# A change to a kernel

A Trainium2 kernel in Tile. Each change is traced through the code before it is run; then its result is given, and at the end why.

## The inputs

From the reference program:

~~~python
kernel_name = 'mk_perceiver_d4_seqx_r4_52ba4f'
~~~

The reference program's inputs, by name, type and shape:

~~~text
x: float32 [16, 64, 256]
ctx_1024: float32 [16, 1601, 256]
mask_BxSxS2_bk1: bool [16, 64, 1601]
mask_1xSxS2_ff0: float32 [1, 64, 1601]
L0_attn_wq: float32 [256, 64]
L0_attn_bq: float32 [64]
L0_attn_wqc: float32 [64, 128]
L0_attn_bqc: float32 [128]
L0_attn_wqr: float32 [256, 128]
L0_attn_bqr: float32 [128]
L0_attn_wkv: float32 [256, 64]
L0_attn_bkv: float32 [64]
L0_attn_wkr: float32 [256, 128]
L0_attn_bkr: float32 [128]
L0_attn_wkc: float32 [64, 128]
L0_attn_bkc: float32 [128]
L0_attn_wv: float32 [64, 256]
L0_attn_bv: float32 [256]
L0_attn_wo: float32 [256, 256]
L0_attn_bo: float32 [256]
L0_ffn_Wg: float32 [8, 256]
L0_ffn_W1: float32 [8, 682, 256]
L0_ffn_W2: float32 [8, 682, 256]
L0_ffn_W3: float32 [8, 256, 682]
L1_xattn_Wq: float32 [256, 512]
L1_xattn_Wk: float32 [256, 512]
L1_xattn_Wv: float32 [256, 512]
L1_xattn_Wo: float32 [512, 256]
L1_xattn_bo: float32 [256]
L1_attn_w_qkv: float32 [768, 256]
L1_attn_b_qkv: float32 [768]
L1_attn_w_out: float32 [256, 256]
L1_attn_b_out: float32 [256]
L1_ffn_w1: float32 [1024, 256]
L1_ffn_conv_w: float32 [1024, 1, 3]
L1_ffn_conv_b: float32 [1024]
L1_ffn_w2: float32 [256, 1024]
L2_xattn_kernel_q: float32 [1, 1, 256, 256]
L2_xattn_kernel_k: float32 [1, 1, 256, 256]
L2_xattn_kernel_v: float32 [1, 1, 256, 256]
L2_xattn_bias_q: float32 [256]
L2_xattn_bias_k: float32 [256]
L2_xattn_bias_v: float32 [256]
L2_attn_Wq: float32 [256, 256]
L2_attn_Wk: float32 [256, 256]
L2_attn_Wv: float32 [256, 256]
L2_attn_Wfc: float32 [256, 256]
L2_attn_bfc: float32 [256]
L2_attn_gamma: float32 [256]
L2_attn_beta: float32 [256]
L2_ffn_wg_red: float32 [16, 256]
L2_ffn_wg: float32 [8, 16]
L2_ffn_w1: float32 [8, 256, 1024]
L2_ffn_b1: float32 [8, 1024]
L2_ffn_w2: float32 [8, 1024, 256]
L2_ffn_b2: float32 [8, 256]
L3_attn_cpe1_w: float32 [256, 1, 3]
L3_attn_cpe1_b: float32 [256]
L3_attn_norm1_g: float32 [256]
L3_attn_norm1_b: float32 [256]
L3_attn_in_w: float32 [256, 256]
L3_attn_in_b: float32 [256]
L3_attn_actp_w: float32 [256, 256]
L3_attn_actp_b: float32 [256]
L3_attn_dwc_w: float32 [256, 1, 3]
L3_attn_dwc_b: float32 [256]
L3_attn_qk_w: float32 [256, 512]
L3_attn_qk_b: float32 [512]
L3_attn_lepe_w: float32 [256, 1, 3]
L3_attn_lepe_b: float32 [256]
L3_attn_out_w: float32 [256, 256]
L3_attn_out_b: float32 [256]
L3_attn_cpe2_w: float32 [256, 1, 3]
L3_attn_cpe2_b: float32 [256]
L3_attn_norm2_g: float32 [256]
L3_attn_norm2_b: float32 [256]
L3_attn_fc1_w: float32 [256, 1024]
L3_attn_fc1_b: float32 [1024]
L3_attn_fc2_w: float32 [1024, 256]
L3_attn_fc2_b: float32 [256]
L3_ffn_router_w: float32 [8, 256]
L3_ffn_w1: float32 [8, 256, 1024]
L3_ffn_w2: float32 [8, 1024, 256]
~~~

## The kernel

This version passes the check below. Parts that the changes do not touch are left out, as marked.

~~~python
import math
import numpy as np
import concourse.bass as bass
import concourse.tile as tile
from concourse import mybir
F32 = mybir.dt.float32
U8 = mybir.dt.uint8
U32 = mybir.dt.uint32
AF = mybir.ActivationFunctionType
ALU = mybir.AluOpType
AX = mybir.AxisListType
PSUM = bass.MemoryType.PSUM
P = 128
B, S, D = 16, 64, 256
NT = B * S // P
NTOK = B * S
# ... lines 17 to 23 left out
E = 8
CAP = max(1, int(1.25 * NTOK / E * 2))
SPARE = P
HIDP = 768
# ... lines 28 to 33 left out
def _constants():
    p = np.arange(P)
    cols, at = [], {}
    def put(name, a):
        a = np.asarray(a, np.float64).reshape(P, -1)
        n = sum(c.shape[1] for c in cols)
        at[name] = (n, a.shape[1])
        cols.append(a)
    same = (p[:, None] // S) == (p[None, :] // S)
# ... lines 43 to 51 left out
    put("spare", NTOK + p[:, None])
# ... lines 53 to 70 left out
    return np.ascontiguousarray(np.concatenate(cols, 1).astype(np.float32)), at
# ... lines 72 to 86 left out
def _layout(inp):
# ... lines 88 to 92 left out
    out = {
        "x": np.ascontiguousarray(a["x"].reshape(NTOK, D)),
# ... lines 95 to 119 left out
    def rows(*mats):
        parts = [m.reshape(E, -1, P, m.shape[2]).transpose(0, 2, 1, 3).reshape(E * P, -1) for m in mats]
# ... lines 122 to 126 left out
    out["L0_experts"] = rows(
# ... lines 128 to 130 left out
    out["L2_experts"] = rows(a["L2_ffn_w1"], a["L2_ffn_w2"], a["L2_ffn_b1"].reshape(E, 8 * P, 1))
    out["L3_experts"] = rows(a["L3_ffn_w1"], a["L3_ffn_w2"])
    pv = []
    for name, n in _PVEC:
# ... lines 135 to 141 left out
        assert v.shape == (P, n), (name, v.shape)
        pv.append(v)
# ... lines 144 to 147 left out
class Net:
# ... lines 149 to 162 left out
    def mm(self, out, lhsT, rhs, start=True, stop=True):
        self.pinned(self.nc.tensor.matmul(out, lhsT, rhs, start=start, stop=stop))
    def tr(self, out, in_):
        n = in_.shape[0]
        self.pinned(self.nc.tensor.transpose(out, in_, self.ident[:n, :n]))
    def psum(self, pool, shape, tag):
        return pool.tile(shape, F32, tag=tag, name=tag)
# ... lines 170 to 177 left out
    def load_constants(self, pool):
# ... lines 179 to 183 left out
        self.cst = pool.tile([P, io["cst"].shape[1]], F32, tag="cst", name="cst")
# ... lines 185 to 209 left out
    def slot(self, pool, tag, parts):
# ... lines 211 to 213 left out
        for src in parts:
            k, n = src.shape
            full, rest = divmod(k, P)
            nch = full + (rest > 0)
# ... lines 218 to 222 left out
            if rest:
                self.nc.sync.dma_start(v[:rest, full, :], src[full * P :, :])
            views.append(v)
# ... lines 226 to 234 left out
    def layernorm(self, small, src, out, eps=1e-5):
# ... lines 236 to 263 left out
    def ready_all(self):
# ... lines 265 to 267 left out
        for h in range(2):
# ... lines 269 to 278 left out
            parts.append((mv, rs))
# ... lines 280 to 323 left out
    def norm_T(self, wk, pp, tag):
        xnT = wk.tile([P, 2, NTOK], F32, tag="xnT", name="xnT")
# ... lines 326 to 337 left out
    def project_T(self, ps, w, xT, cols, tok):
        n = w.shape[1]
        for kc in range(n):
            self.mm(ps, w[:, kc, cols], xT[:, kc, tok], kc == 0, kc == n - 1)
    def project_N(self, ps, xT, t, w, cols=slice(None)):
        n = w.shape[1]
        for kc in range(n):
            self.mm(ps, xT[:, kc, t * P : (t + 1) * P], w[:, kc, cols], kc == 0, kc == n - 1)
    def probs_T(self, sp, pst, Sx, bias, scale, total):
        nc = self.nc
        nc.scalar.activation(Sx, Sx, AF.Exp, bias=bias, scale=scale, accum_out=total)
# ... lines 349 to 360 left out
    def L0_xattn(self, _):
        nc, tc = self.nc, self.tc
        with (
            tc.tile_pool(name="l0x", bufs=1) as wk,
            tc.tile_pool(name="l0xm", bufs=4) as small,
        ):
# ... lines 367 to 373 left out
            ):
# ... lines 375 to 379 left out
                def fetch(b):
                    m8 = sp.tile([P, S2], U8, tag="m8", name="m8", bufs=1)
                    nc.sync.dma_start(m8[0:S], self.io["mask0"][b])
                    nc.sync.dma_start(m8[S:P], self.io["mask0"][b])
                    cn, cT = self.load_ctx(b, "ctx_ones")
                    for kc in range(2):
                        state[2 * b + kc] = dict(b=b, kc=kc, cn=cn, cT=cT, m8=m8, S=[])
# ... lines 387 to 399 left out
                def scores(u, c):
# ... lines 401 to 413 left out
                    st["S"].append(Sx)
# ... lines 415 to 439 left out
                def turn(u, c):
                    st = state[u]
                    Sx = st["S"][c]
                    if c == 3:
                        kn = _key_rows(12)
                        ps = self.psum(pst, [P, 4, P], "pst")
                        for j in range(4):
                            self.tr(ps[:kn, j, :], Sx[:, j, 3 * P : 3 * P + kn])
                        st["tail"] = sp.tile([P, 4, P], F32, tag="PTt", name="PTt")
                        self.pinned(nc.scalar.activation(st["tail"][:kn], ps[:kn], AF.Exp))
                    st["PT"] = []
                    for j in range(4):
                        ps = self.psum(pst, [P, 3, P], "pst")
                        for i in range(3):
                            self.tr(ps[:, i, :], Sx[:, j, i * P : (i + 1) * P])
                        PT = sp.tile([P, 3, P], F32, tag="PT", name="PT", bufs=8)
                        self.pinned(nc.scalar.activation(PT, ps, AF.Exp))
                        st["PT"].append(PT)
# ... lines 458 to 501 left out
                fetch(0)
                prepare(0)
                for n in range(N + 9):
                    if n % 8 == 0 and n // 8 + 1 < B:
                        fetch(n // 8 + 1)
# ... lines 507 to 512 left out
                    if 0 <= n - 5 < N:
                        turn(*divmod(n - 5, 4))
# ... lines 515 to 525 left out
    def L1_xattn(self, w):
        nc, tc = self.nc, self.tc
        Wq, WkT, Wv, Wo = w
        HD, G, LAG = 64, 2, 16
        pin = self.pinned
        with (
            tc.tile_pool(name="l1x", bufs=1) as wk,
            tc.tile_pool(name="l1xm", bufs=4) as small,
        ):
            qT = wk.tile([P, 4, NTOK], F32, tag="qT", name="qT")
# ... lines 536 to 552 left out
            ):
                self.fixed = True
                qk, cT, cn, top, low, acc, Z, ZT = {}, {}, {}, {}, {}, {}, {}, {}
                tiles, oT = {}, {}
# ... lines 557 to 571 left out
                def scores(b, kt):
# ... lines 573 to 579 left out
                    st = tiles[b, kt] = ring.tile([P, 512], F32, tag="st", name="st")
# ... lines 581 to 586 left out
                def turn(b):
                    ps = self.psum(pst, [P, 4, P], "pst")
                    for g in range(4):
                        self.tr(ps[:, g, :], top[b][:, g * P : (g + 1) * P])
                    nm = small.tile([P, 4], F32, tag="nm", name="nm")
                    pin(nc.vector.tensor_reduce(nm, ps, AX.X, ALU.max, negate=True))
                    top[b] = sp.tile([P, 4, P], F32, tag="diag", name="diag", bufs=1)
                    pin(nc.vector.tensor_tensor(
                        top[b], self.ident.unsqueeze(1).to_broadcast([P, 4, P]),
                        nm.unsqueeze(2).to_broadcast([P, 4, P]), ALU.mult,
                    ))
# ... lines 598 to 602 left out
                def lower(b, kt):
                    kn = _key_rows(kt)
                    st = tiles[b, kt][:kn]
                    pin(nc.vector.tensor_tensor(st, st, low[b][:kn], ALU.add))
                    pin(nc.scalar.activation(st, st, AF.Exp, scale=HD**-0.5))
                def values(b, kt):
                    kn = _key_rows(kt)
                    st = tiles.pop((b, kt))
# ... lines 611 to 636 left out
                def heads(b):
                    if b % 2 == 0:
                        oT[b // 2] = sp.tile([P, 4, P], F32, tag="oT", name="oT")
                    po = self.psum(pst, [P, 4, S], "pst")
                    for j in range(4):
                        for c in range(2):
                            for i in range(2):
                                h = 2 * j + i
                                self.mm(
                                    po[i * HD : (i + 1) * HD, j, :],
# ... lines 647 to 649 left out
                    pin(nc.vector.tensor_copy(
                        oT[b // 2][:, :, (b % 2) * S : (b % 2 + 1) * S], po
# ... lines 652 to 658 left out
                def at(t, fn, *args):
                    extra.setdefault(t, []).append((fn, args))
                at(3, self.add_bias, 2)
                for b in range(B):
                    t = NKT * b
                    at(t + NKT, turn, b)
# ... lines 665 to 672 left out
                def fetch(b):
                    (cT[b],) = self.slot(self.stream, "ctxT", (self.io["ctxT"][b],))
# ... lines 675 to 682 left out
                fetch(0)
                for j in range(4):
                    keys(0, j)
                for t in range(NKT * B + LAG + 3):
                    b, kt = divmod(t, NKT)
                    if b + 1 < B and kt == 0:
                        fetch(b + 1)
# ... lines 690 to 704 left out
    def L2_xattn(self, w):
# ... lines 706 to 708 left out
        with (
            tc.tile_pool(name="l2x", bufs=1) as wk,
            tc.tile_pool(name="l2xm", bufs=4) as small,
        ):
            qT = wk.tile([P, 2, NTOK], F32, tag="qT", name="qT")
# ... lines 714 to 725 left out
            with (
# ... lines 727 to 729 left out
                tc.tile_pool(name="l2x_o", bufs=1, space=PSUM) as pso,
            ):
# ... lines 732 to 779 left out
                def outputs(t, two):
                    po = self.psum(pso, [P, D], "pso")
                    for kt in range(NKT):
                        kn = _key_rows(kt)
                        for i, (L, v) in enumerate(two):
                            self.mm(
                                po[i * S : (i + 1) * S, :], L[:kn, kt, :], v[:kn, kt, :],
                                kt == 0, kt == NKT - 1,
                            )
                    nc.vector.scalar_tensor_tensor(
                        self.x[:, t, :], po, 0.0, self.x[:, t, :], ALU.max, ALU.add
# ... lines 791 to 793 left out
                for b in range(B):
# ... lines 795 to 799 left out
                    two.append((logits(b, kT), v))
# ... lines 801 to 804 left out
    def L3_xattn(self, _):
        nc, tc = self.nc, self.tc
        with (
            tc.tile_pool(name="l3x", bufs=1) as wk,
            tc.tile_pool(name="l3xs", bufs=2) as sp,
            tc.tile_pool(name="l3xm", bufs=4) as small,
        ):
            xnT = wk.tile([P, 2, NTOK], F32, tag="xnT", name="xnT")
# ... lines 813 to 902 left out
        py = self.psum(pst, [P, D], "pst")
# ... lines 904 to 918 left out
    def two_values(self, V, t, pp, xT, w, bias):
        n, k = w.shape[1], xT.shape[0]
        bias = bias.rearrange("p (a i f) -> p a i f", i=2, f=16)
        ps = self.psum(pp, [P, 2, 8, 2, 16], "pst")
        for u in range(2):
            for kc in range(n):
                self.mm(
                    ps[:, u].rearrange("p a i f -> p (a i f)"),
                    xT[:, kc, (t + u) * P : (t + u + 1) * P], w[:k, kc, :],
# ... lines 928 to 937 left out
    def L0_attn(self, w):
        nc, tc = self.nc, self.tc
        wq, wkv, wqc, wkc, wqr, wkr, wv, wo = w
        with (
            tc.tile_pool(name="l0a", bufs=1) as wk,
            tc.tile_pool(name="l0am", bufs=4) as small,
            tc.tile_pool(name="l0a_s", bufs=1, space=PSUM) as pss,
        ):
            S4 = self.psum(pss, [P, 4, 2, 2, 2, S], "S4")
            qT = wk.tile([P, 2, NTOK], F32, tag="qT", name="qT")
            k2 = wk.tile([P, 2, 2, NTOK], F32, tag="k2", name="k2")
# ... lines 949 to 953 left out
            ):
# ... lines 955 to 957 left out
                cl = [wn.tile([64, 1, NTOK], F32, tag=f"cl{d}", name="cl") for d in range(2)]
# ... lines 959 to 1021 left out
            ):
# ... lines 1023 to 1048 left out
                def turn(t):
                    Sx = state[t]
                    PT = sp.tile([P, 8, P], F32, tag="PT", name="PT")
                    for g in range(2):
                        ps = self.psum(pst, [P, 4, P], "pst")
                        for i in range(4):
                            self.tr(ps[:, i, :], Sx[:, 4 * g + i, :])
                        self.pinned(nc.scalar.copy(PT[:, 4 * g : 4 * g + 4, :], ps))
                    state[t] = PT
# ... lines 1058 to 1067 left out
                for n in range(NT + 5):
# ... lines 1069 to 1076 left out
                    if 0 <= n - 2 < NT:
                        turn(n - 2)
# ... lines 1079 to 1103 left out
    def elu1_T(self, sp, out, ps, bias, shape):
        nc = self.nc
        e = sp.tile(shape, F32, tag="elu_e", name="elu_e")
# ... lines 1107 to 1113 left out
    def L1_attn(self, w):
# ... lines 1115 to 1117 left out
        with (
            tc.tile_pool(name="l1a", bufs=1) as wk,
            tc.tile_pool(name="l1a_s", bufs=1, space=PSUM) as pss,
        ):
            S4 = self.psum(pss, [P, 4, 2, 2, 2, S], "S4")
            qT = wk.tile([P, 2, NTOK], F32, tag="qT", name="qT")
# ... lines 1124 to 1204 left out
    def L2_attn(self, w):
        nc, tc, pin = self.nc, self.tc, self.pinned
        Wq, Wk, Wv, Wfc = w
        with (
            tc.tile_pool(name="l2a", bufs=1) as wk,
# ... lines 1210 to 1213 left out
            tc.tile_pool(name="l2a_o", bufs=1, space=PSUM) as pso,
        ):
# ... lines 1216 to 1218 left out
            qT = wk.tile([P, 2, NTOK], F32, tag="qT", name="qT")
            kT = wk.tile([P, 2, NTOK], F32, tag="kT", name="kT")
# ... lines 1221 to 1244 left out
            def last(t):
                ps = self.psum(pso, [P, D], "py")
# ... lines 1247 to 1263 left out
            def attend(t):
                rec = small.tile([P, 1], F32, tag="rec", name="rec")
                pin(nc.vector.reciprocal(rec, tot[t]))
                ps = self.psum(pso, [P, D], "av")
# ... lines 1268 to 1282 left out
            def turn(t):
                ps = self.psum(pst, [P, P], "pst")
                self.tr(ps, Sx[t])
                Sx[t] = sp.tile([P, P], F32, tag="PT", name="PT")
                pin(nc.scalar.copy(Sx[t], ps))
# ... lines 1288 to 1292 left out
            for n in range(NT + 5):
                for lag, fn in (
                    (0, scores), (5, last), (4, back), (3, normal), (2, attend), (1, turn),
                    (0, values),
                ):
                    if 0 <= n - lag < NT:
                        fn(n - lag)
            self.fixed = False
    def first_max(self, small, lg, m, oh):
        nc = self.nc
        shape = [P, NT, E]
        nc.vector.tensor_reduce(m, lg, AX.X, ALU.max)
        nc.vector.tensor_tensor(oh, lg, m.to_broadcast(shape), ALU.is_equal)
        nc.vector.scalar_tensor_tensor(
            oh, oh, -float(E), self.c("iota8").unsqueeze(1).to_broadcast(shape), ALU.mult, ALU.add
        )
        lo = small.tile([P, NT, 1], F32, tag="first", name="first", bufs=2)
        nc.vector.tensor_reduce(lo, oh, AX.X, ALU.min)
        nc.vector.tensor_tensor(oh, oh, lo.to_broadcast(shape), ALU.is_equal)
    def top2(self, small, lg):
        nc = self.nc
        oh = small.tile([P, 2 * NT, E], F32, tag="oh", name="oh")
        gate = small.tile([P, 2 * NT], F32, tag="gate", name="gate")
        m = small.tile([P, 2, NT, 1], F32, tag="m", name="m")
        self.first_max(small, lg, m[:, 0], oh[:, :NT, :])
        lg2 = small.tile([P, NT, E], F32, tag="lg2", name="lg2")
        nc.vector.scalar_tensor_tensor(lg2, oh[:, :NT, :], -BIG, lg, ALU.mult, ALU.add)
        self.first_max(small, lg2, m[:, 1], oh[:, NT:, :])
        e2 = small.tile([P, NT], F32, tag="e2", name="e2")
        nc.vector.tensor_tensor(e2, m[:, 1, :, 0], m[:, 0, :, 0], ALU.subtract)
        nc.scalar.activation(e2, e2, AF.Exp)
        g1, g2 = gate[:, :NT], gate[:, NT:]
        nc.vector.tensor_scalar(g1, e2, 1.0, None, ALU.add)
        nc.vector.reciprocal(g1, g1)
        nc.vector.tensor_tensor(g2, e2, g1, ALU.mult)
        return oh, gate
    def places(self, small, pp, oh, K):
        nc = self.nc
        G, pad = K * NT, 8
        flat = oh.rearrange("p g e -> p (g e)")
        ps = self.psum(pp, [P, G, E], "pst")
        self.mm(ps.rearrange("p g e -> p (g e)"), self.c("ones"), flat)
        within = self.psum(pp, [P, G, E], "pst")
        self.mm(within.rearrange("p g e -> p (g e)"), self.c("tri"), flat)
        cum = [small.tile([P, pad + G, E], F32, tag=f"cum{i}", name="cum") for i in range(2)]
        for c in cum:
            nc.vector.memset(c[:, :pad, :], 0.0)
        nc.vector.tensor_copy(cum[0][:, pad:, :], ps)
        step = 1
        while step < G:
            nc.vector.tensor_tensor(
                cum[1][:, pad:, :], cum[0][:, pad:, :], cum[0][:, pad - step : pad - step + G, :],
                ALU.add,
            )
            cum.reverse()
            step *= 2
        place = small.tile([P, G, E], F32, tag="place", name="place")
        nc.vector.tensor_tensor(place, within, cum[0][:, pad - 1 : pad - 1 + G, :], ALU.add)
        return place, cum[0][:, pad + NT - 1, :], cum[0][:, pad + G - 1, :]
    def slots(self, small, pp, oh, gate, place, count, K, tiles):
        nc = self.nc
        G = K * NT
        full = small.tile([P, E, 8], F32, tag="full", name="full")
        nc.vector.tensor_tensor(
            full, count.unsqueeze(2).to_broadcast([P, E, 8]),
            self.c("steps").unsqueeze(1).to_broadcast([P, E, 8]), ALU.is_gt,
        )
        num = small.tile([P, E], F32, tag="num", name="num")
        nc.vector.tensor_reduce(num, full, AX.X, ALU.add)
        before = full
        nc.vector.tensor_tensor(
            before, num.unsqueeze(1).to_broadcast([P, E, E]),
            self.c("below").rearrange("p (a b) -> p a b", b=E), ALU.mult,
        )
        base = small.tile([P, E], F32, tag="base", name="base")
        nc.vector.tensor_reduce(base, before, AX.X, ALU.add)
        end = small.tile([P, E], F32, tag="end", name="end")
        nc.vector.tensor_tensor(end, base, num, ALU.add)
        past = small.tile([P, tiles, E], F32, tag="past", name="past")
        nc.vector.tensor_tensor(
            past, self.c("iota24")[:, :tiles].unsqueeze(2).to_broadcast([P, tiles, E]),
            end.unsqueeze(1).to_broadcast([P, tiles, E]), ALU.is_ge,
        )
        who = small.tile([P, tiles], F32, tag="who", name="who")
# ... lines 1377 to 1382 stand in the diff
        lo = small.tile([P, G], F32, tag="slot", name="slot")
        nc.vector.tensor_reduce(lo, place, AX.X, ALU.add)
        hi = small.tile([P, G], F32, tag="hi", name="hi")
        nc.vector.tensor_scalar(hi, lo, 1.0 / P, -63.5 / P, ALU.mult, ALU.add)
        nc.vector.tensor_scalar(hi, hi, MAGIC, MAGIC, ALU.add, ALU.subtract)
        nc.vector.scalar_tensor_tensor(lo, hi, -float(P), lo, ALU.mult, ALU.add)
        V = small.tile([P, 3, G, tiles], F32, tag="V", name="V")
        shape = [P, G, tiles]
        nc.vector.tensor_tensor(
            V[:, 2], self.c("iota24")[:, :tiles].unsqueeze(1).to_broadcast(shape),
            hi.unsqueeze(2).to_broadcast(shape), ALU.is_equal,
        )
        nc.gpsimd.tensor_tensor(V[:, 1], V[:, 2], gate.unsqueeze(2).to_broadcast(shape), ALU.mult)
        for k in range(K):
            g = slice(k * NT, (k + 1) * NT)
            nc.vector.tensor_tensor(
                V[:, 0, g], V[:, 2, g], self.c("tok").unsqueeze(2).to_broadcast([P, NT, tiles]),
                ALU.mult,
            )
        ps = self.psum(pp, [P, 3, tiles], "pst")
        for g in range(0, G, 4):
            R = small.tile([P, 4, P], F32, tag="R", name="R", bufs=2)
            nc.vector.tensor_tensor(
                R, self.c("iota128").unsqueeze(1).to_broadcast([P, 4, P]),
                lo[:, g : g + 4].unsqueeze(2).to_broadcast([P, 4, P]), ALU.is_equal,
            )
            for i in range(4):
                self.mm(ps, R[:, i, :], V[:, :, g + i, :], g + i == 0, g + i == G - 1)
        spare = self.c("spare")
        none = small.tile([P, tiles], F32, tag="none", name="none")
        nc.vector.tensor_scalar(none, ps[:, 2, :], -1.0, 1.0, ALU.mult, ALU.add)
        nc.vector.tensor_scalar(none, none, spare, None, ALU.mult)
        token = small.tile([P, tiles], U32, tag="token", name="token")
# ... lines 1416 to 1425 stand in the diff
        def fetch(i, rows):
            W = wp.tile([P, width], F32, tag="W", name="W", bufs=3)
            r = nc.values_load(
                rows[0:1, i : i + 1], [mybir.EngineType.SP], min_val=0, max_val=(E - 1) * P
            )
            for o in (slice(0, cols), slice(cols, width)):
                nc.sync.dma_start(W[:, o], self.io[weights][bass.ds(r, P), o])
            return W
        def gather(i):
            xs = sp.tile([P, D], F32, tag="xs", name="xs", bufs=3)
            nc.gpsimd.indirect_dma_start(
                xs, None, xin, bass.IndirectOffsetOnAxis(token[:, i : i + 1], 0),
                bounds_check=NTOK + SPARE - 1,
            )
            return xs
        def turn(xs):
            ps = self.psum(pst, [P, 2, P], "pst")
            for kc in range(2):
                self.tr(ps[:, kc, :], xs[:, kc * P : (kc + 1) * P])
            xT = sp.tile([P, 2, P], F32, tag="xT", name="xT")
            self.evac(xT, ps)
            return xT
        self.fixed = True
        W, xs = {0: fetch(0, rows)}, [gather(0), gather(1)]
# ... lines 1450 to 1463 stand in the diff
            for c in range(n):
                self.mm(po, hT[:, c, :], W2[:, c, :], c == 0, c == n - 1)
            y = sp.tile([P, D], F32, tag="y", name="y")
            nc.vector.tensor_scalar(y, po, share[:, i : i + 1], None, ALU.mult)
            nc.gpsimd.indirect_dma_start(
# ... lines 1469 to 1474 stand in the diff
                self.x[:, t : t + 2, :],
                total[t * P : (t + 2) * P, :].rearrange("(t p) d -> p t d", p=P),
            )
        if name != "l3":
            self.ready_all()
    def gate_logits(self, name, small, pst):
        nc, pin = self.nc, self.pinned
        xin = self.dram.tile([NTOK + SPARE, D], F32, tag=f"{name}i", name=f"{name}i")
        nc.sync.dma_start(
            xin[NTOK:, :].rearrange("p (a d) -> p a d", d=64),
            self.zero.unsqueeze(1).to_broadcast([P, D // 64, 64]),
        )
        lg = small.tile([P, NT, E], F32, tag="lg", name="lg")
        self.fixed = True
        if name == "l2":
            sq = small.tile([E, 16], F32, tag="sq", name="sq")
            nc.vector.tensor_tensor(sq, self.wg2, self.wg2, ALU.mult)
            nr = small.tile([E, 1], F32, tag="nr", name="nr")
            nc.vector.tensor_reduce(nr, sq, AX.X, ALU.add)
            nc.gpsimd.tensor_tensor(nr, nr, self.c("pow")[:E, 1:2], ALU.pow)
            nc.vector.tensor_scalar(nr, nr, 1e-4, None, ALU.max)
            nc.vector.reciprocal(nr, nr)
            wu = small.tile([E, 16], F32, tag="wu", name="wu")
            nc.vector.tensor_scalar(wu, self.wg2, nr, None, ALU.mult)
            ps = self.psum(pst, [P, E], "pst")
            self.tr(ps[:16, :], wu)
            wuT = small.tile([16, E], F32, tag="wuT", name="wuT")
            nc.vector.tensor_copy(wuT, ps[:16, :])
        turned = {}
        def turn(t):
            nc.sync.dma_start(xin[t * P : (t + 1) * P, :], self.xn[:, t, :])
            ps = self.psum(pst, [P, 2, P], "pst")
            for kc in range(2):
                self.tr(ps[:, kc, :], self.xn[:, t, kc * P : (kc + 1) * P])
            turned[t] = small.tile([P, 2, P], F32, tag="gx", name="gx", bufs=2)
            pin(nc.scalar.copy(turned[t], ps))
        def logits(t):
            xT = turned.pop(t)
            ps = self.psum(pst, [P, P], "pst")
            if name == "l2":
                w = self.gates[:, :, 2 * E : 2 * E + 16]
                for kc in range(2):
                    self.mm(ps[:16, :], w[:, kc, :], xT[:, kc, :], kc == 0, kc == 1)
                xr = small.tile([16, P], F32, tag="xr", name="xr", bufs=2)
                pin(nc.vector.tensor_copy(xr, ps[:16, :]))
                turned[t] = xr
                return
            o = 0 if name == "l0" else E
            for kc in range(2):
                self.mm(ps[:, :E], xT[:, kc, :], self.gates[:, kc, o : o + E], kc == 0, kc == 1)
            pin(nc.vector.tensor_copy(lg[:, t, :], ps[:, :E]))
        def reduced(t):
            if name == "l2":
                ps = self.psum(pst, [P, P], "pst")
                self.mm(ps[:, :E], turned.pop(t), wuT)
                pin(nc.vector.tensor_copy(lg[:, t, :], ps[:, :E]))
        for t in range(NT + 2):
            if t < NT:
                turn(t)
            if 0 <= t - 1 < NT:
                logits(t - 1)
            if 0 <= t - 2 < NT:
                reduced(t - 2)
            if t == 3:
                self.normalise()
        self.fixed = False
        return xin, lg
    def two_choices(self, small, pst, oh, gate, cap=None):
        nc = self.nc
        place, one, count = self.places(small, pst, oh, 2)
        if cap is not None:
            own = small.tile([P, 2 * NT, E], F32, tag="own", name="own")
            nc.vector.tensor_copy(own[:, :NT, :], place[:, :NT, :])
            nc.vector.tensor_tensor(
                own[:, NT:, :], place[:, NT:, :], one.unsqueeze(1).to_broadcast([P, NT, E]),
                ALU.subtract,
            )
            nc.vector.scalar_tensor_tensor(own, own, float(cap), oh, ALU.is_le, ALU.mult)
            kept = small.tile([P, 2 * NT], F32, tag="kept", name="kept")
            nc.vector.tensor_reduce(kept, own, AX.X, ALU.add)
            nc.vector.tensor_tensor(gate, gate, kept, ALU.mult)
        return self.slots(small, pst, oh, gate, place, count, 2, 23)
    def L0_ffn(self, _):
        nc, tc = self.nc, self.tc
        with (
            tc.tile_pool(name="l0f", bufs=1) as wk,
# ... lines 1561 to 1565 left out
            tc.tile_pool(name="l0f_o", bufs=2, space=PSUM) as pso,
        ):
            xin, lg = self.gate_logits("l0", small, pst)
            slots = self.two_choices(small, pst, *self.top2(small, lg))
            def hidden(W, xT):
                W1 = W[:, : 2 * HIDP].rearrange("p (c n) -> p c n", n=HIDP)
                W2 = W[:, 2 * HIDP : 4 * HIDP].rearrange("p (c n) -> p c n", n=HIDP)
                hT = sp.tile([P, NC0, P], F32, tag="hT", name="hT")
                for g in range(0, NC0, 3):
                    p1 = self.psum(psh, [P, 3, P], "p1")
                    p2 = self.psum(psh, [P, 3, P], "p2")
                    for w, ps in ((W1, p1), (W2, p2)):
                        for c in range(3):
                            cols = slice((g + c) * P, (g + c + 1) * P)
                            self.project_T(ps[:, c, :], w, xT, cols, slice(None))
                    s = sp.tile([P, 3, P], F32, tag="s", name="s", bufs=1)
                    nc.scalar.activation(s, p1, AF.Silu)
                    nc.vector.tensor_tensor(hT[:, g : g + 3, :], p2, s, ALU.mult)
                return hT
            self.experts(
                "l0", xin, slots, "L0_experts", 4 * HIDP + NC0 * D, 4 * HIDP, 23, wk, sp, pst, pso, hidden
            )
    def L2_ffn(self, _):
        nc, tc = self.nc, self.tc
        shape = [P, NT, E]
        with (
            tc.tile_pool(name="l2f", bufs=1) as wk,
# ... lines 1593 to 1597 left out
            tc.tile_pool(name="l2f_o", bufs=2, space=PSUM) as pso,
        ):
            xin, lg = self.gate_logits("l2", small, pst)
            m = small.tile([P, NT, 1], F32, tag="m", name="m")
            oh = small.tile(shape, F32, tag="oh", name="oh")
            self.first_max(small, lg, m, oh)
            nc.vector.tensor_tensor(lg, lg, m.to_broadcast(shape), ALU.subtract)
# ... lines 1605 to 1608 left out
            place, _one, count = self.places(small, pst, oh, 1)
            slots = self.slots(small, pst, oh, score[:, :, 0], place, count, 1, 15)
            gate = small.tile(shape, F32, tag="gate", name="gate")
            nc.vector.tensor_tensor(gate, oh, score.to_broadcast(shape), ALU.mult)
            gT = small.tile([E, NTOK], F32, tag="gT", name="gT")
# ... lines 1614 to 1622 left out
            self.experts(
                "l2", xin, slots, "L2_experts", 4104, 2048, 15, wk, sp, pst, pso,
                self.gelu_hidden(sp, psh, 4096),
            )
    def gelu_hidden(self, sp, psh, bias=None):
        nc = self.nc
        def hidden(W, xT):
            W1 = W[:, :2048].rearrange("p (c n) -> p c n", n=1024)
            hT = sp.tile([P, 8, P], F32, tag="hT", name="hT")
            for g in range(0, 8, 4):
                ps = self.psum(psh, [P, 4, P], "psh")
                for c in range(4):
                    cols = slice((g + c) * P, (g + c + 1) * P)
                    self.project_T(ps[:, c, :], W1, xT, cols, slice(None))
                if bias is None:
                    nc.scalar.activation(hT[:, g : g + 4, :], ps, AF.Gelu)
                else:
                    for c in range(4):
                        b = W[:, bias + g + c : bias + g + c + 1]
                        nc.scalar.activation(hT[:, g + c, :], ps[:, c, :], AF.Gelu, bias=b)
            return hT
        return hidden
    def L3_ffn(self, _):
        nc, tc = self.nc, self.tc
        with (
            tc.tile_pool(name="l3f", bufs=1) as wk,
# ... lines 1649 to 1653 left out
            tc.tile_pool(name="l3f_o", bufs=2, space=PSUM) as pso,
        ):
            xin, lg = self.gate_logits("l3", small, pst)
            slots = self.two_choices(small, pst, *self.top2(small, lg), cap=CAP)
            self.experts(
                "l3", xin, slots, "L3_experts", 4096, 2048, 23, wk, sp, pst, pso,
# ... lines 1660 to 1664 left out
    def quant_parts(self, pp, w, tag):
# ... lines 1666 to 1669 left out
        def mean():
            ps = self.psum(pp, [P, 1], tag)
            self.mm(ps, self.c("ones"), a[:, 0:1])
            pin(nc.vector.tensor_scalar(m, ps, 1.0 / (P * w.shape[1]), 1e-5, ALU.mult, ALU.max))
# ... lines 1674 to 1694 left out
    def quant_x(self, k):
        nc = self.nc
        self.quant_next = k + 1
        if k < NT:
            self.xscale[k] = self.token_scale(self.xn[:, k, :], "xs")
# ... lines 1700 to 1704 left out
        if 0 <= k - 2 < NT:
            xt = self.xn[:, k - 2, :]
            self.pinned(nc.vector.tensor_scalar(
                xt, xt, MAGIC, self.xscale.pop(k - 2)[:, 0:1], ALU.subtract, ALU.mult
# ... lines 1709 to 1715 left out
    def L1_ffn(self, _):
        nc, tc = self.nc, self.tc
        w1, w2 = self.w1, self.w2
        NH, NU, U = 8, 4, 256
        pin = self.pinned
        cw, cb = self.pv("L1_ffn_conv_w"), self.pv("L1_ffn_conv_b")
        with (
            tc.tile_pool(name="l1f", bufs=2) as wk,
            tc.tile_pool(name="l1fs", bufs=2) as sp,
            tc.tile_pool(name="l1f_p", bufs=3, space=PSUM) as pp,
            tc.tile_pool(name="l1f_n", bufs=1, space=PSUM) as pn,
        ):
# ... lines 1728 to 1731 left out
            xT, hT, conv, nat, sc, hb, po = {}, {}, {}, {}, {}, {}, {}
            def turn_x(u):
# ... lines 1734 to 1740 left out
                xT[u] = wk.tile([P, 2, U], F32, tag="xT", name="xT")
                pin(nc.scalar.copy(xT[u], ps))
            def rows(n, i):
                u, g = divmod(n, 4)
                c = 2 * g + i
                return (
                    hT[u][:, c, :].rearrange("p (b s) -> p b s", s=S),
                    conv[n][:, i, :].rearrange("p (b s) -> p b s", s=S), c,
                )
            def first(n):
                u, g = divmod(n, 4)
                if g == 0:
                    hT[u] = wk.tile([P, NH, U], F32, tag="hT", name="hT", bufs=3)
                ps = conv[n] = self.psum(pp, [P, 2, U], "ps")
                for i in range(2):
                    c = 2 * g + i
                    self.project_T(ps[:, i, :], w1, xT[u], slice(c * P, (c + 1) * P), slice(None))
                for i in range(2):
                    o, p, c = rows(n, i)
# ... lines 1760 to 1762 left out
            def outer(n):
                for i in range(2):
                    o, p, c = rows(n, i)
# ... lines 1766 to 1773 left out
            def gate(n):
                u, g = divmod(n, 4)
                o = hT[u][:, 2 * g : 2 * g + 2, :]
                pin(nc.scalar.activation(o, o, AF.Silu))
            def natural(t):
                u, i = divmod(t, 2)
                nat[t] = self.psum(pn, [P, NH, P], "nat")
                for c in range(NH):
                    self.tr(nat[t][:, c, :], hT[u][:, c, i * P : (i + 1) * P])
# ... lines 1783 to 1798 left out
            def second(t, h):
                if h == 0:
                    po[t] = self.psum(pn, [P, D], "po")
                for c in range(4 * h, 4 * h + 4):
                    self.mm(po[t], hb[t][:, c, :], w2[:, c, :], c == 0, c == NH - 1)
            def into_x(t):
                pin(nc.vector.scalar_tensor_tensor(
                    self.x[:, t, :], po[t], sc[t][:, 0:1], self.x[:, t, :], ALU.mult, ALU.add
# ... lines 1807 to 1855 left out
    def L3_attn(self, w):
# ... lines 1857 to 1859 left out
        NH, NU, U = 8, 4, 256
# ... lines 1861 to 1863 left out
        with (
            tc.tile_pool(name="l3a", bufs=NU) as wk,
            tc.tile_pool(name="l3as", bufs=2) as sp,
            tc.tile_pool(name="l3am", bufs=4) as small,
            tc.tile_pool(name="l3a_p", bufs=8, space=PSUM) as pp,
        ):
# ... lines 1870 to 1881 left out
            def project(w, src, c0=0):
                ps = bank()
                for c in range(2):
                    cols = slice(c0 + c * P, c0 + (c + 1) * P)
                    self.project_T(ps[:, c, :], w, src, cols, slice(None))
# ... lines 1887 to 1918 left out
            def norm(conv, tag, extra=None):
                out, nat, due = [], [], None
                ahead = conv(0)
                for u in range(NU + 1):
                    now = None
                    if u < NU:
                        src = ahead
                        if u + 1 < NU:
                            ahead = conv(u + 1)
                        ps = turned(src, to_nat)
                        now = measure(ps)
                        nat.append(ps)
                    if due is not None:
                        n = wk.tile([P, 2, U], F32, tag=tag, name=tag)
                        normal(n, *due)
                        out.append(n)
# ... lines 1935 to 1962 left out
            for u in range(NU):
# ... lines 1964 to 1970 left out
                x0T.append(T("a"))
# ... lines 1972 to 1980 left out
            def first(u):
                x1T.append(T("c"))
# ... lines 1983 to 1992 left out
            for u in range(NU):
                xnT.append(T("b"))
                scaled(xnT[u], turned(n1[u], to_feat), pv("norm1_g"), pv("norm1_b"))
            xi0 = []
            for u in range(NU):
                ps = project(in_w, xnT[u])
                xi0.append(T("a"))
                pin(nc.vector.tensor_tensor(xi0[u], ps, wide(pv("in_b")), ALU.add))
            xi = []
            for u in range(NU):
                xi.append(T("e"))
# ... lines 2004 to 2010 left out
            for u in range(NU):
# ... lines 2012 to 2016 left out
                qT.append(T("d"))
# ... lines 2018 to 2028 left out
                v.append(T("a"))
                pin(nc.scalar.copy(v[u], ps))
                k.append(T("f"))
                pin(nc.vector.scalar_tensor_tensor(k[u], e, 1.0, z, ALU.min, ALU.max))
                lepe.append(self.xn[:, 2 * u : 2 * u + 2, :])
# ... lines 2034 to 2039 left out
            for u in range(NU):
                ps = project(actp_w, xnT[u])
                act.append(T("b"))
                biased(act[u], ps, AF.Silu, pv("actp_b"))
            kvm = {}
            def products(u):
                pk = [self.psum(pp, [P, 2, 2, P], "ps") for _ in range(2)]
                for i in range(2):
                    for c in range(2):
                        for r in range(2):
                            rows, cols = slice(r * S, r * S + S), slice(c * P, (c + 1) * P)
                            self.mm(pk[r][:, i, c, :], k[u][rows, i, cols], v[u][rows, i, cols])
# ... lines 2052 to 2104 left out
            for u in range(NU):
                ps = project(out_w, y[u])
                x2T.append(T("a"))
# ... lines 2108 to 2112 left out
                x3T.append(T("d"))
# ... lines 2114 to 2124 left out
            xn2T, hT = [], {}
            for u in range(NU):
                xn2T.append(T("c"))
                scaled(xn2T[u], turned(n2[u], to_feat), pv("norm2_g"), pv("norm2_b"))
            def hidden(u):
                hT[u] = sp.tile([P, NH, U], F32, tag="hT", name="hT")
                for g in range(0, NH, 2):
                    ps = project(FC1, xn2T[u], g * P)
                    for c in range(2):
                        pin(nc.scalar.activation(
                            hT[u][:, g + c, :], ps[:, c, :], AF.Gelu,
                            bias=pv("fc1_b")[:, g + c : g + c + 1],
                        ))
            def output(u):
                for i in range(2):
                    po = self.psum(pp, [P, D], "ps")
                    self.project_N(po, hT[u], i, FC2)
                    self.finish_x(2 * u + i, po)
            for u in range(NU + 1):
                if u < NU:
                    hidden(u)
# ... lines 2146 to 2152 left out
    def run(self, out, stages=STAGES):
        tc = self.tc
        with (
            tc.tile_pool(name="const", bufs=1) as const,
            tc.tile_pool(name="stat", bufs=3) as self.stat,
            tc.tile_pool(name="dram", bufs=1, space=bass.MemoryType.DRAM) as self.dram,
            tc.tile_pool(name="wst", bufs=2) as self.wpool,
            tc.tile_pool(name="stream", bufs=2) as self.stream,
        ):
# ... lines 2162 to 2167 left out
            for i, name in enumerate(stages):
# ... lines 2169 to 2171 left out
                getattr(self, name)(held.pop(name))
# ... lines 2173 to 2176 left out
def build(nc, arrays, stages=Net.STAGES):
    io = {}
    for name, a in arrays.items():
        dt = U8 if a.dtype == bool else F32
        io[name] = nc.dram_tensor(f"in_{name}_dram", a.shape, dt, kind="ExternalInput").ap()
    out = nc.dram_tensor("out_0_dram", (NTOK, D), F32, kind="ExternalOutput").ap()
# ... lines 2183 to 2192 left out
~~~

## The check

Each version is built for the chip and then run in the instruction-level simulator with its race detector on. The run must end, and the outputs must be finite and agree with the reference within bounds. A version can fail by a data race, a semaphore race, a deadlock, NaN or inf, wrong values, a read of memory that it has not written, or a refusal by the build. The simulator fills memory that was never written with NaN and refuses most reads of bytes that still belong to an earlier tile. Tile gives a tile its slot at its first write; tiles of one tag take their slots in the order in which the code first writes them, while other ready work may be reordered; a deadlock over slots is found when the kernel is built.

## Change 1, to the kernel above

~~~diff
--- before.py
+++ after.py
@@ -1377,6 +1377,8 @@
         nc.vector.tensor_reduce(who, past, AX.X, ALU.add)
         rows = small.tile([P, tiles], U32, tag="rows", name="rows")
         nc.vector.tensor_scalar(rows, who, float(E - 1), float(P), ALU.min, ALU.mult)
+        used = small.tile([P, 1], U32, tag="used", name="used")
+        nc.vector.tensor_copy(used, end[:, E - 1 : E])
         nc.vector.tensor_scalar(base, base, float(P), -1.0, ALU.mult, ALU.add)
         nc.vector.tensor_tensor(place, place, base.unsqueeze(1).to_broadcast([P, G, E]), ALU.add)
         nc.vector.tensor_tensor(place, place, oh, ALU.mult)
@@ -1416,10 +1418,10 @@
         nc.vector.tensor_tensor(token, ps[:, 0, :], none, ALU.add)
         share = small.tile([P, tiles], F32, tag="share", name="share")
         nc.vector.tensor_copy(share, ps[:, 1, :])
-        return rows, token, share
+        return rows, token, share, used
     def experts(self, name, xin, slots, weights, width, cols, tiles, wp, sp, pst, pso, hidden):
         nc = self.nc
-        rows, token, share = slots
+        rows, token, share, used = slots
         total = self.dram.tile([NTOK + SPARE, D], F32, tag=f"{name}o", name=f"{name}o")
         nc.sync.dma_start(total[:NTOK, :].rearrange("(t p) d -> p t d", p=P), self.x)
         nc.sync.dma_start(total[NTOK:, :], xin[NTOK:, :])
@@ -1450,14 +1452,12 @@
         rest = sp.tile([P, tiles], U32, tag="rest", name="rest", bufs=1)
         self.pinned(nc.gpsimd.tensor_copy(rest, rows))
         W[1] = fetch(1, rest)
-        xT = turn(xs.pop(0))
-        for i in range(tiles):
-            if i + 2 < tiles:
-                W[i + 2] = fetch(i + 2, rest)
-                xs.append(gather(i + 2))
-            hT = hidden(W[i], xT)
-            if i + 1 < tiles:
-                xT = turn(xs.pop(0))
+        xT = [turn(xs.pop(0))]
+        def tile(i, ahead):
+            ahead(i + 2)
+            hT = hidden(W[i], xT.pop())
+            if xs:
+                xT.append(turn(xs.pop(0)))
             n = hT.shape[1]
             W2 = W.pop(i)[:, cols : cols + n * D].rearrange("p (c n) -> p c n", n=D)
             po = self.psum(pso, [P, D], "pso")
@@ -1469,6 +1469,37 @@
                 total, bass.IndirectOffsetOnAxis(token[:, i : i + 1], 0), y, None,
                 bounds_check=NTOK + SPARE - 1, compute_op=ALU.add,
             )
+        def ahead(i):
+            if i < tiles:
+                W[i] = fetch(i, rest)
+                xs.append(gather(i))
+        sure = tiles - (E - 1)
+        for i in range(sure):
+            tile(i, ahead if i + 2 < sure else lambda i: None)
+        count = nc.values_load(used[0:1, 0:1], min_val=sure, max_val=tiles)
+        def alone(i):
+            W = Ws.pop()
+            if i + 1 < tiles:
+                Ws.append(fetch(i + 1, rest))
+            hT = hidden(W, turn(gather(i)))
+            n = hT.shape[1]
+            W2 = W[:, cols : cols + n * D].rearrange("p (c n) -> p c n", n=D)
+            po = self.psum(pso, [P, D], "pso")
+            for c in range(n):
+                self.mm(po, hT[:, c, :], W2[:, c, :], c == 0, c == n - 1)
+            y = sp.tile([P, D], F32, tag="y", name="y")
+            nc.vector.tensor_scalar(y, po, share[:, i : i + 1], None, ALU.mult)
+            nc.gpsimd.indirect_dma_start(
+                total, bass.IndirectOffsetOnAxis(token[:, i : i + 1], 0), y, None,
+                bounds_check=NTOK + SPARE - 1, compute_op=ALU.add,
+            )
+        def more(i):
+            if i < tiles:
+                with self.tc.If(count > i):
+                    alone(i)
+                    more(i + 1)
+        Ws = [fetch(sure, rest)]
+        more(sure)
         self.fixed = False
         for t in range(0, NT, 2):
             nc.sync.dma_start(
~~~

### Trace

1. The diff in order.
 - `slots`: new tile `used`, [P, 1] U32, pool `small`, tag `used`, copied from `end[:, E - 1 : E]` on VectorE.
 - `slots` return and `experts` unpack: three values become four.
 - The loop body becomes `tile(i, ahead)`; `xT` becomes a list. Tags W (bufs=3), xs (bufs=3), xT, hT, y and the tags `pst` and `pso` are unchanged.
 - The scatter into `total` keeps its form. `ahead` fetches W and gathers xs.
 - The plain loop covers `sure = tiles - (E - 1)` tiles. `count` is loaded into registers from `used`.
 - `alone(i)` runs one further tile under nested `tc.If(count > i)`, and `more` recurses. `Ws` carries one prefetched W from each level to the next.

2. `used`. Does the value exist before the read, and is it the tile total? `end = base + num` is written by VectorE just before `past`. The later rewrite `tensor_scalar(base, base, float(P), -1.0, ...)` changes `base`, not `end`. `num` counts steps below each expert's count, so it is the ceiling of count/128, and `base` is the sum over earlier experts as `below` selects them. Column 7 of `end` is therefore the number of used tiles. It is a small whole number, exact in fp32 and in U32. The operand is one SBUF column on VectorE, the same kind of F32 to U32 output as `rows`. The added space is one small padded slot per buffer. Closed.

3. Bounds of the count. L0 and L3 use K=2: 2048 assignments make at least 2048/128 = 16 tiles and at most 16 + 7 = 23. `sure` = 23 - 7 = 16. L2 uses K=1: at least 1024/128 = 8, at most 15, `sure` = 8. Does the cap in L3 lower the count? `own` changes only `gate`; `place` and `count` pass to `slots` unaltered. `min_val=sure, max_val=tiles` holds in all three.

4. Does skipping tiles change values? In a tile at or beyond the count, no position matches `hi`, so `ps[:, 2, :]` is 0, `none` is the spare row and `share` is 0. Its addition is zero to rows NTOK and up, which the final read `total[t * P : (t + 2) * P, :]` never touches for t up to 6. `count > 16` admits tile 16 exactly when 17 tiles or more exist, and `count > 22` admits the last. No off-by-one.

5. The straight part with `sure` = 16. Start: W = {0, 1}, xs = [0, 1], and `turn` takes 0.
 - i=0: fetch 2 and gather 2, hidden uses xT 0, turn takes 1, W 0 is popped.
 - i=7: fetch 9 and gather 9, turn takes 8.
 - i=13: `i + 2 < sure` is 15 < 16, so fetch 15 and gather 15; turn takes 14.
 - i=14: the lambda does nothing, turn takes 15.
 - i=15: xs is empty, nothing is turned.
 Every W 0..15 is popped once. W 2 needs a third slot and W 3 the slot of W 0, whose last reader was traced at i=0. The local function named `tile` does not disturb `sp.tile`, which is an attribute. Closed.

6. Scatters. Can two accumulates into `total` overlap across the If boundary? The Trainium skill's DMA page warns that an accumulating DMA needs a wait on the earlier one's semaphore. `total` is a pool tile and every access is traced, so Tile supplies that wait, inside an If as outside. The index rows inside one tile are distinct: a used slot is a distinct assignment with a distinct token within an expert, and spare rows are NTOK + p. Closed.

7. The tags used wholly inside one level. In `alone(16)`, xs, xT, hT, `pst`, `pso` and y are first written and last read in the body of If 16, before `more(17)` opens the next If. Their releases depend only on instructions of that body, so If 17 can take their slots once those releases have been scheduled. Nothing is held.

8. W across levels. Who holds the three W slots? Tile makes one release per tile, dependent on all its accessors, and an If is scheduled as a discrete unit whose inside cannot interleave with the outside.
 - W16: first written by `Ws = [fetch(sure, rest)]`, outside every If. Read in the body of If 16.
 - W17: first written in the body of If 16, read in If 17, which is nested in it.
 - W18: first written in the body of If 17, read in If 18.
 - W19: first written in the body of If 18 by `Ws.append(fetch(i + 1, rest))` with i=18.

9. Where can each release stand? W16 belongs to the outer level. At that level its readers are part of the unit If 16, so a release at its own level comes after that unit, which contains Ifs 17 to 22. W17 belongs to body 16, and its release there follows unit If 17. W18 belongs to body 17, and its release follows unit If 18.

10. Count at the first write of W19, inside body 18. W16, W17 and W18 are all unreleased: three tiles on `bufs=3`. The write needs a slot. The nearest release, that of W18, waits for unit If 18 to end, and If 18 contains the write. The write of W17 needed only the second slot and that of W18 the third, so the cycle first closes at W19. In L2 the same happens at W11, with W8, W9 and W10 held.

11. Does this turn on data? No: the recursion `more(i + 1)` is traced in Python to depth 7 whatever `count` is at run time. What remains open is whether a release may sit inside a deeper block than the one where the tile was first written. The skipped path argues against it, since the slot must be freed on that path too. With such inner releases W16 would be free after the matmuls of `alone(16)`, and W19 would fit.

12. Other places. `fetch` in a nested If loads an SP register from `rest`, column i+1 at most 22, inside the tile. A W fetched for a level not taken has no reader, but its write remains traced. `self.mm` inside the Ifs is pinned with `self.fixed` True; the body of `pinned` is left out, so its chain across blocks cannot be judged. `count` is loaded without an engine list, and the If needs it on every engine working inside; the default is not printed.

13. Weighing. Index arithmetic, values and the scatter order hold. The weak place is the weight tile handed one level deeper seven times over three slots. If releases stand at the level of the first write, the build meets a slot cycle at W19 of L0, before anything runs. The forecast is a deadlock over slots found at build; a pass is left possible by release placement inside inner blocks.

Verdict before the run: it deadlocks (chance of passing: 39 in 100).

### Result

The version deadlocked.

~~~text
DeadlockException: Deadlock detected!
Tile W_11775 (needed by I-11774, BassTileConditionalBlock from kernel.py::1498) is waiting for a slot of tag 'W' (without tag= or offset=, a tile's tag is its name) of pool 'l0f' (bufs=3); only 2 of that tag's slots are held (by W_11691, W_11705), but this control-flow block can't start until as many are free as its body uses.
If the tiles on a line above must be live at the same time, raise bufs= for their tag or give some of them another tag.
  line 2221, in kernel: build(nc, arrays)
  line 2214, in build: with tile.TileContext(nc) as tc:
~~~

## Trying a fix

Steps 8 to 10 found it: slots of tag W, `bufs=3`, pile up across nested Ifs. By id spacing, held W_11691 and W_11705 are likely tiles 16 and 17, and W_11775 tile 18. Each weight tile must be fetched and read in one level.

~~~diff
--- before.py
+++ after.py
@@ -1479,7 +1479,5 @@
         count = nc.values_load(used[0:1, 0:1], min_val=sure, max_val=tiles)
         def alone(i):
-            W = Ws.pop()
-            if i + 1 < tiles:
-                Ws.append(fetch(i + 1, rest))
+            W = fetch(i, rest)
             hT = hidden(W, turn(gather(i)))
             n = hT.shape[1]
@@ -1499,5 +1497,4 @@
                     alone(i)
                     more(i + 1)
-        Ws = [fetch(sure, rest)]
         more(sure)
         self.fixed = False
~~~

Each W inside an If is now written and last read before the next nested If opens, so its release needs nothing from deeper levels and no slot is carried down; the straight tiles' slots are freed earlier. Space and values stay the same. The remaining risk is a fault the build had not reached: the left-out body of `pinned` may link instructions across blocks, or seven nested levels may exhaust registers. The slot argument weighs more. Chance of passing: 72 in 100.

The patched version passed the check.

The run confirms that a W fetched and read inside one If lets the build finish and the values agree; the patched version was not run on a chip. The patch cures the fault for the check. It gives up the change's weight prefetch from one level to the next, but the nested Ifs still skip unused tiles. L0, L2 and L3 share `experts`, so no other place needs mending. Which tile each id names remains an inference. The try's sentence that each weight tile "must be fetched and read in one level" is too strict: the message also names a larger `bufs` or other tags, and what is needed is enough free slots when a block starts.

## Why change 1 failed

The ground comes from the message, as it puts it for the block refused here: this control-flow block can't start until as many slots of tag `W` are free as its body uses. A tile first written outside a block and read inside it holds its slot until that block is done. That nested blocks add their own demand is inferred: one slot was free, and the body of what is likely If 17 writes one W at its own level, yet the block was refused. Before the change there was no If: the plain loop popped `W[i]` in the same body that had fetched `i + 2`, so three slots were enough.

On a chip. The build stops while the instructions are being ordered, so no program exists and nothing reaches a chip.

The trace in hindsight. Steps 8 and 9 decided it, and both hold: each W is written one level above its readers and held across the nested If. Step 10 is false in where the build stops: it says that "the cycle first closes at W19", with three tiles unreleased. The message shows two slots held and a block refused before it starts; by the ids this is likely If 17, whose first W is W18. Step 13 repeats the error in "a slot cycle at W19 of L0"; its forecast of a deadlock over slots found at build is right. The count for L2 at W11 was not reached. Step 11's doubt, whether a release can sit in a deeper block, is settled as far as the held tiles show: the one that is likely W16 was not freed. Step 7 is borne out: the other tags stay inside one level in the patched version too, and seven nested levels build. Step 12 left the `pinned` chain and the default engine list of `values_load` open; the patched version keeps both and passes.

To carry over. When a pooled tile is first written outside a `tc.If`, at the top level or in an enclosing If, and is still held as the block starts, compare the free slots of its tag at that block's start with the slots that block's body uses beyond those its own tiles already hold, nested blocks included, and not only with the slot wanted at each single write.
